# A change to a kernel

A Trainium2 kernel in raw Bass. Each change is traced through the code before it is run; then its result is given, and at the end why.

## The inputs

The reference program's inputs, by name, type and shape:

~~~text
x: float32 [6250, 512]
src: int32 [100000]
dst: int32 [100000]
L0_gnn_W_src: float32 [512, 512]
L0_gnn_b_src: float32 [512]
L0_gnn_W_dst: float32 [512, 512]
L0_gnn_b_dst: float32 [512]
L0_gnn_W_val: float32 [512, 512]
L0_gnn_b_val: float32 [512]
L0_gnn_attn_l: float32 [8, 64]
L0_gnn_attn_r: float32 [8, 64]
L0_ffn_Wr: float32 [512, 8]
L0_ffn_br: float32 [8]
L0_ffn_W1: float32 [8, 512, 256]
L0_ffn_b1: float32 [8, 256]
L0_ffn_W2: float32 [8, 256, 512]
L0_ffn_b2: float32 [8, 512]
~~~

## The kernel

This version passes the check below. Parts that the changes do not touch are left out, as marked.

~~~python
from contextlib import ExitStack
import concourse.bass as bass
from concourse import mybir
F32 = mybir.dt.float32
BF16 = mybir.dt.bfloat16
I32 = mybir.dt.int32
ALU = mybir.AluOpType
ACT = mybir.ActivationFunctionType
AX_X = mybir.AxisListType.X
RMAX = bass.bass_isa.ReduceOp.max
P = 128
N = 6250
E = 100000
D = 512
KC = D // P
H = 8
HD = D // H
NT = -(-N // P)
# ... lines 19 to 24 stand in the diff
Q = 8
WG = 4
# ... lines 27 to 29 left out
S = 4
SCH = 7
ROW = D + H
SUM = D + 3 * H
NX = 8
HID = 256
FT = NT + NX - 1
XROW = D + 2
NEG_SLOPE = 0.2
LN_EPS = 1e-5
BANK = 512
FAR = 1 << 20
assert STEPS == NWORD * WORD and NG == NPASS * Q and SCH * P >= STEPS + Q * G and EPAD >= E
class Chain:
    def __init__(self, eng, sem):
        self.eng, self.sem, self.n, self.made = eng, sem, 0, 0
    def __call__(self, ins):
        ins.then_inc(self.sem, 1)
        self.n, self.made = self.n + 1, self.made + 1
        self.eng.wait_ge(self.sem, self.n)
def wait(eng, sem, value):
    if not isinstance(value, int) or value > 0:
        eng.wait_ge(sem, value)
def looped(eng, chain, first, last, body):
    per, base, before = (chain.per, chain.n, chain.made) if chain else (0, 0, 0)
# ... lines 55 to 61 left out
def below(count):
    return lambda t: not isinstance(t, int) or t < count
def tiles(eng, chain, count, ring, step, straight=1):
    def one_pass(k):
        before = chain.made if chain else 0
        for r in range(ring):
            if not isinstance(k, int) or ring * k + r < count:
                step(ring * k + r, r, k)
        if chain and isinstance(k, int):
            chain.per = chain.made - before
    last = count // ring - 1
    for k in range(straight):
        one_pass(k)
    looped(eng, chain, straight, last, one_pass)
    for k in range(last, -(-count // ring)):
        one_pass(k)
def carry_wait(dve, c):
    dve.tensor_scalar(c.junk[:, 0:1], c.junk[:, 1:2], 1.0, None, ALU.mult)
def tensors(nc, ctx, tag):
    sb = lambda name, shape, dt=F32: ctx.enter_context(nc.sbuf_tensor(f"{tag}_{name}", shape, dt))
    ps = lambda name, shape, dt=F32: ctx.enter_context(nc.psum_tensor(f"{tag}_ps_{name}", shape, dt))
    sem = lambda name: ctx.enter_context(nc.semaphore(f"{tag}_{name}"))
    return sb, ps, sem
def constants(nc, c):
    with ExitStack() as ctx:
        _, _, sem = tensors(nc, ctx, "cst")
        made, ordered = sem("made"), sem("ordered")
        block = ctx.enter_context(nc.Block())
        @block.gpsimd
        def _(pool):
            pool.iota(c.lane_i[:, :], pattern=[[1, P]], base=0, channel_multiplier=0).then_inc(made, 1)
            pool.iota(c.part_i[:, :], pattern=[[0, 1]], base=0, channel_multiplier=1).then_inc(made, 1)
            pool.iota(c.step_i[:, :], pattern=[[P, SCH]], base=0, channel_multiplier=1).then_inc(made, 1)
            pool.iota(c.count_i[:, :], pattern=[[1, STEPS + 1]], base=0, channel_multiplier=0).then_inc(made, 1)
        @block.vector
        def _(dve):
            link = Chain(dve, ordered)
            dve.wait_ge(made, 4)
            dve.tensor_copy(c.step[:, :], c.step_i[:, :])
            dve.tensor_copy(c.count[:, :], c.count_i[:, :])
            dve.memset(c.ones[:, :], 1.0)
            dve.memset(c.zeros_bf[:, :], 0.0)
            dve.memset(c.junk[:, :], 0.0)
            dve.memset(c.eps[:, :], LN_EPS)
            link(dve.tensor_copy(c.lane[:, :], c.lane_i[:, :]))
# ... lines 107 to 121 stand in the diff
        std = sb("std", [P, 2, 1])
        rstd = sb("rstd", [P, 2, 1])
        xn = sb("xn", [P, 2, D])
        xT = sb("xT", [P, 2, D])
        row = sb("row", [P, 2, ROW])
# ... lines 127 to 133 stand in the diff
        transposed, copied, projected, row_ready = sem("transposed"), sem("copied"), sem("projected"), sem("row_ready")
        ordered = sem("ordered")
        exists = below(NT)
# ... lines 137 to 149 stand in the diff
                sp.dma_start(xt[0:n, r], x[bass.ds(i * P, n), :]).then_inc(x_in[r], 16)
            def store(i, s):
                sp.wait_ge(row_ready, i + 1)
                sp.dma_start(table[bass.ds(i * P, P), :], row[:, s]).then_inc(row_out[s], 16)
            def step(i, r, k):
                if exists(i + 3):
# ... lines 156 to 159 left out
            tiles(sp, None, NT, 4, step)
            sp.wait_ge(row_out[0], 16 * (NT // 2 + 1))
            sp.wait_ge(row_out[1], 16 * (NT // 2))
# ... lines 163 to 178 stand in the diff
                link(dve.bn_stats(stats[:, s], xt[:, r]))
                carry_wait(dve, c)
                dve.bn_aggr(mv[:, s], stats[:, s]).then_inc(moments, 1)
                dve.wait_ge(moments, i + 1)
                dve.wait_ge(std_ready, i + 1)
                link(dve.reciprocal(rstd[:, s], std[:, s]))
                wait(dve, transposed, i - 1)
                dve.tensor_scalar(xn[:, s], xt[:, r], mv[:, s, 0:1], rstd[:, s], ALU.subtract, ALU.mult).then_inc(xn_ready, 1)
            def evacuate(i, s, turn):
# ... lines 188 to 196 stand in the diff
                if exists(i + 2):
                    normalise(i + 2, (r + 2) % 4, k + (r + 2) // 4)
                evacuate(i, r % 2, 2 * k + r // 2)
            tiles(dve, link, NT, 4, step)
        @block.scalar
        def _(act):
            def root(i, s):
                act.wait_ge(moments, i + 1)
                act.activation(std[:, s], mv[:, s, 1:2], ACT.Sqrt, bias=c.eps[:, 0:1]).then_inc(std_ready, 1)
            def copy(i, s):
                act.wait_ge(transposed, i + 1)
                wait(act, projected, i - 1)
                act.copy(xT[:, s], ps_t[s][:, :]).then_inc(copied, 1)
            root(0, 0)
            copy(0, 0)
            root(1, 1)
            def step(i, r, k):
                if exists(i + 2):
                    root(i + 2, r % 2)
                if exists(i + 1):
                    copy(i + 1, (r + 1) % 2)
            tiles(act, None, NT, 4, step)
        @block.tensor
        def _(pe):
            def transpose(i, s):
                pe.wait_ge(xn_ready, i + 1)
                wait(pe, copied, i - 1)
                for k in range(KC):
                    ins = pe.transpose(ps_t[s][:, k * P:(k + 1) * P], xn[:, s, k * P:(k + 1) * P], c.ident[:, :])
                ins.then_inc(transposed, 1)
            def project(i, s):
# ... lines 228 to 256 stand in the diff
        tile_i = sb("tile_i", [P, SCH], I32)
        rows_i = sb("rows_i", [P, 2, SCH, P], I32)
        rows_f = sb("rows_f", [P, 2, SCH, P])
        passed = sb("passed", [NT, STEPS + 1])
        brow = sb("brow", [1, STEPS + 1])
# ... lines 262 to 272 stand in the diff
        ps_r = [ps(f"r{i}", [P, P]) for i in range(2)]
        pads_ready, padded, dst_in = sem("pads_ready"), sem("padded"), sem("dst_in")
        counted, summed, tiles_ready = sem("counted"), sem("summed"), sem("tiles_ready")
# ... lines 276 to 282 stand in the diff
            sp.dma_start(src_pad[0:E].rearrange("(a b) -> a b", b=800), src.rearrange("(a b) -> a b", b=800)).then_inc(padded, 16)
            sp.dma_start(dst_pad[0:E].rearrange("(a b) -> a b", b=800), dst.rearrange("(a b) -> a b", b=800)).then_inc(padded, 16)
            sp.wait_ge(pads_ready, 2)
# ... lines 286 to 299 stand in the diff
                    pool.indirect_dma_start(
                        out=rows_i[:, which, ch], out_offset=None, in_=pad_rows.rearrange("(t e) -> t e", e=P),
                        in_offset=bass.IndirectOffsetOnAxis(ap=tile_i[:, ch:ch + 1], axis=0)).then_inc(rows_in, 16)
            pool.wait_ge(rows_in, 16 * 2 * SCH)
# ... lines 304 to 329 stand in the diff
                                       accum_out=block_of[:, ch]))
            link(dve.tensor_tensor(tile_f[:, :], c.step[:, :], block_of[:, :, 0], ALU.subtract))
            link(dve.tensor_scalar(tile_f[:, :], tile_f[:, :], float(ET - 1), None, ALU.min))
            dve.tensor_copy(tile_i[:, :], tile_f[:, :]).then_inc(tiles_ready, 1)
            dve.tensor_scalar(passed[:, :], c.count[0:NT, :], lcol[:, 0:1], None, ALU.is_gt).then_inc(passed_ready, 1)
# ... lines 335 to 338 left out
            link(dve.tensor_tensor(flags, brow[:, 1:STEPS + 1], brow[:, 0:STEPS], ALU.subtract))
            link(dve.tensor_tensor(flag[:, :, :], flag[:, :, :], bits[:, :, :].broadcast_to([1, NWORD, WORD]), ALU.mult))
# ... lines 341 to 358 stand in the diff
            for ch in range(SCH):
                ins = dve.tensor_scalar(rows_f[:, 1, ch], rows_f[:, 1, ch], block_of[:, ch], None, ALU.subtract)
            link(ins)
            dve.engine_nop().then_inc(rows_ready, 1)
# ... lines 363 to 365 left out
                ch = n % SCH
                dve.tensor_copy(out[:, ch * P:(ch + 1) * P], ps_r[n % 2][:, :]).then_inc(kept, 1)
# ... lines 368 to 375 stand in the diff
                      start=True, stop=True).then_inc(brow_done, 1)
            pe.wait_ge(rows_ready, 1)
# ... lines 378 to 383 stand in the diff
        index = sb("index", [P, Q, G], I32)
        rows = sb("rows", [P, Q, G, ROW])
# ... lines 386 to 392 left out
        z2 = sb("z2", [P, S, G, H])
# ... lines 394 to 402 left out
        ps_den = ps("den", [P, 2 * BANK])
        indexed, gathered = sem("indexed"), [sem(f"gathered{q}") for q in range(Q)]
        hot_ready, hot_turned, hot_copied = sem("hot_ready"), sem("hot_turned"), sem("hot_copied")
        er_ready, logits_ready, weights_ready = sem("er_ready"), sem("logits_ready"), sem("weights_ready")
        messages_ready, summed = sem("messages_ready"), sem("summed")
# ... lines 408 to 410 left out
        ordered, filled = sem("ordered"), sem("filled")
        block = ctx.enter_context(nc.Block())
        @block.sync
        def _(sp):
            sp.sem_inc(out_free, 2)
            def store(b, s, turn):
                sp.wait_ge(block_read, b + 2)
                sp.dma_start(sums[bass.ds(b * P, P), :], out[:, s * SUM:(s + 1) * SUM]).then_inc(block_out[s], 16)
                sp.wait_ge(block_out[s], 16 * (turn + 1))
                sp.sem_inc(out_free, 1)
            with sp.Fori(0, NT // 2) as k:
                for s in range(2):
                    store(2 * k + s, s, k)
            store(NT - 1, 0, NT // 2)
        @block.gpsimd
        def _(pool):
            pool.memset(junk[:, :], 0.0).then_inc(filled, 1)
            pool.wait_ge(filled, 1)
            def gather(g, q):
                pool.wait_ge(indexed, g + 1)
                pool.tensor_tensor(junk[:, q:q + 1], junk[:, Q:Q + 1], junk[:, Q:Q + 1], ALU.add).then_inc(filled, 1)
                for j in range(G):
                    pool.indirect_dma_start(
                        out=rows[:, q, j], out_offset=None, in_=table,
                        in_offset=bass.IndirectOffsetOnAxis(ap=index[:, q, j:j + 1], axis=0)).then_inc(gathered[q], 16)
            def one_pass(k):
                for q in range(Q):
                    gather(Q * k + q, q)
            one_pass(0)
            looped(pool, None, 1, NPASS, one_pass)
            for g in range(NG, NG + 2):
                gather(g, g % Q)
        @block.vector
        def _(dve):
# ... lines 445 to 447 left out
            def hots(g, q):
                wait(dve, summed, g - Q + 1)
                for j in range(G):
                    ins = dve.tensor_scalar(hot16[:, q, j], lane16[:, :], c.step_dst[:, bass.ds(g * G + j, 1)], None, ALU.is_equal)
# ... lines 452 to 560 left out
        def _(pe):
# ... lines 562 to 567 left out
            def spread(g, b, e):
# ... lines 569 to 571 left out
                for j in range(G):
                    for part in range(3):
                        ins = pe.matmul(ps_er[e][:, j], hotT[:, b, j], stage[:, b, j, part], start=part == 0, stop=part == 2)
# ... lines 575 to 592 left out
            def accumulate(g, q):
# ... lines 594 to 597 left out
                with pe.If(((word >> (q % WG * G)) & (2 ** G - 1)) != 0):
                    for j in range(G):
                        with pe.If(((word >> (q % WG * G + j)) & 1) == 1):
# ... lines 601 to 605 left out
                            ins = open_block()
                            if j == G - 1:
                                ins.then_inc(summed, 1)
                        with pe.Else():
                            ins = step_products(q, j)
                            if j == G - 1:
                                ins.then_inc(summed, 1)
                with pe.Else():
                    for j in range(G):
                        ins = step_products(q, j)
                    ins.then_inc(summed, 1)
# ... lines 617 to 635 left out
def node_update_phase(nc, c, x, sums, x1_rows, Wr, br):
    with ExitStack() as ctx:
        sb, ps, sem = tensors(nc, ctx, "upd")
        wr = sb("wr", [P, KC, NX])
        brb = sb("brb", [P, NX])
        agg = sb("agg", [P, 4, SUM])
        xt = sb("xt", [P, 4, D])
# ... lines 643 to 649 stand in the diff
        xT = sb("xT", [P, 2, D])
        ps_t = [ps(f"t{i}", [P, D]) for i in range(2)]
        ps_r = [ps(f"r{i}", [P, NX]) for i in range(2)]
# ... lines 653 to 658 stand in the diff
        exists = below(NT)
        block = ctx.enter_context(nc.Block())
        @block.sync
        def _(sp):
            sp.dma_start(wr[:, :, :], Wr.rearrange("(k p) n -> p k n", p=P)).then_inc(weights_in, 16)
            sp.dma_start(brb[:, :], br.rearrange("(o n) -> o n", o=1).broadcast_to([P, NX])).then_inc(weights_in, 16)
            def load(i, r):
                wait(sp, added, i - 3)
                n = NLAST if isinstance(i, int) and i == NT - 1 else P
                sp.dma_start(agg[:, r], sums[bass.ds(i * P, P), :]).then_inc(tile_in[r], 16)
                sp.dma_start(xt[0:n, r], x[bass.ds(i * P, n), :]).then_inc(tile_in[r], 16)
            def store(i, s):
                sp.wait_ge(xn_ready, i + 1)
                sp.dma_start(x1_rows[bass.ds(i * P, P), :], row[:, s]).then_inc(row_out[s], 16)
            def step(i, r, k):
                if exists(i + 3):
# ... lines 675 to 677 left out
                load(i, i)
# ... lines 679 to 728 stand in the diff
                act.copy(xT[:, s], ps_t[s][:, :]).then_inc(copied, 1)
            root(0, 0)
            root(1, 1)
            copy(0, 0)
            def step(i, r, k):
                if exists(i + 2):
                    root(i + 2, r % 2)
                if exists(i + 1):
                    copy(i + 1, (r + 1) % 2)
            tiles(act, None, NT, 4, step)
        @block.tensor
        def _(pe):
            def transpose(i, s):
                pe.wait_ge(xn_ready, i + 1)
                wait(pe, copied, i - 1)
                for k in range(KC):
                    ins = pe.transpose(ps_t[s][:, k * P:(k + 1) * P], xn[:, s, k * P:(k + 1) * P], c.ident[:, :])
                ins.then_inc(transposed, 1)
            def route(i, s):
                pe.wait_ge(copied, i + 1)
                wait(pe, routes_read, i - 1)
                for k in range(KC):
                    ins = pe.matmul(ps_r[s][:, :], xT[:, s, k * P:(k + 1) * P], wr[:, k], start=k == 0, stop=k == KC - 1)
                ins.then_inc(routed, 1)
            pe.wait_ge(weights_in, 32)
            transpose(0, 0)
            def step(i, r, k):
                if exists(i + 1):
# ... lines 757 to 763 stand in the diff
        score = sb("score", [P, NT, NX])
# ... lines 765 to 769 left out
        tiles = sb("tiles", [P, NX])
        tiles_i = sb("tiles_i", [P, NX], I32)
# ... lines 772 to 786 left out
        ps_list = ps("list", [P, FT])
# ... lines 788 to 793 stand in the diff
        @block.vector
        def _(dve):
            link = Chain(dve, ordered)
            route = c.route[:, :].rearrange("p (t e) -> p t e", e=NX)
            dve.memset(zeros[:, :], 0.0)
            dve.tensor_scalar(beyond[:, :], c.part[:, :], float(NLAST), None, ALU.is_ge)
            link(dve.tensor_scalar(rank8[:, :], c.lane[:, 0:NX], -1.0, float(NX), ALU.mult, ALU.add))
            link(dve.tensor_reduce(best[:, :], route, AX_X, ALU.max))
# ... lines 802 to 807 left out
            dve.engine_nop().then_inc(chosen_ready, 1)
# ... lines 809 to 833 left out
            for t in range(NT):
                wait(dve, listed, t - 1)
# ... lines 836 to 846 left out
            link(dve.scalar_tensor_tensor(listed_f[:, 1], ps_list[:, :], -1.0, listed_f[:, 0], ALU.add, ALU.add))
            link(dve.tensor_copy(c.nodes[:, :], listed_f[:, 1]))
        @block.tensor
        def _(pe):
            pe.wait_ge(chosen_ready, 1)
            flat = chosen[:, :, :].rearrange("p t e -> p (t e)")
            pe.matmul(ps_in[:, :], c.upper[:, :], flat, start=True, stop=True)
            pe.matmul(ps_tot[:, :], c.ones[:, :], flat, start=True, stop=True).then_inc(counted, 1)
# ... lines 855 to 869 stand in the diff
        h = sb("h", [P, 2, HID])
        hT = sb("hT", [P, 2, HID])
        yo = sb("yo", [P, 2, D])
        ps_x = [ps(f"x{i}", [P, D]) for i in range(2)]
# ... lines 874 to 893 stand in the diff
                if t >= R:
                    pool.wait_ge(y_ready, t - R + 1)
                pool.indirect_dma_start(out=rows[:, t % R], out_offset=None, in_=x1_rows,
                                        in_offset=bass.IndirectOffsetOnAxis(ap=c.nodes[:, t:t + 1], axis=0)).then_inc(gathered[t % R], 16)
# ... lines 898 to 909 left out
        def _(dve):
            link = Chain(dve, ordered)
            def normalise(t, r, turn):
                dve.wait_ge(gathered[r], 16 * (turn + 1))
                wait(dve, x_turned, t - 1)
                dve.tensor_scalar(xn[:, r % 2], rows[:, r, 0:D], rows[:, r, D:D + 1], rows[:, r, D + 1:XROW],
                                  ALU.subtract, ALU.mult).then_inc(xn_ready, 1)
# ... lines 917 to 932 stand in the diff
            ahead = {}
            def step(t, r, k):
                if exists(t + 3):
# ... lines 936 to 947 left out
        def _(act):
            def copy(t, s):
                act.wait_ge(x_turned, t + 1)
                wait(act, h_done, t - 1)
                act.copy(xT[:, s], ps_x[s][:, :]).then_inc(xT_ready, 1)
            def relu(t, s):
                act.wait_ge(h_turned, t + 1)
                wait(act, y_done, t - 1)
                act.activation(hT[:, s], ps_t[:, s], ACT.Relu).then_inc(hT_ready, 1)
            copy(0, 0)
            copy(1, 1)
            def step(t, r, k):
                relu(t, r % 2)
                if exists(t + 2):
                    copy(t + 2, r % 2)
            tiles(act, None, FT, R, step)
        @block.tensor
        def _(pe):
            def turn_x(t, s):
                pe.wait_ge(xn_ready, t + 1)
                wait(pe, xT_ready, t - 1)
                for k in range(KC):
                    ins = pe.transpose(ps_x[s][:, k * P:(k + 1) * P], xn[:, s, k * P:(k + 1) * P], c.ident[:, :])
                ins.then_inc(x_turned, 1)
            def first(t, s, e):
# ... lines 973 to 979 stand in the diff
                pe.wait_ge(h_ready, t + 1)
                wait(pe, hT_ready, t - 1)
                for k in range(HC):
                    ins = pe.transpose(ps_t[:, s, k * P:(k + 1) * P], h[:, s, k * P:(k + 1) * P], c.ident[:, :])
                ins.then_inc(h_turned, 1)
            def second(t, s, e):
# ... lines 986 to 997 stand in the diff
            ahead = {}
            def step(t, r, k):
                turn_h(t, r % 2)
                if exists(t + 2):
# ... lines 1002 to 1012 left out
class Shared:
    def __init__(self, nc, ctx):
        sb = lambda name, shape, dt=F32: ctx.enter_context(nc.sbuf_tensor(name, shape, dt))
# ... lines 1016 to 1020 left out
        self.part = sb("part", [P, 1])
        self.step = sb("step", [P, SCH])
        self.count = sb("count", [P, STEPS + 1])
        self.ones = sb("ones", [P, P])
        self.zeros_bf = sb("zeros_bf", [P, D], BF16)
        self.junk = sb("junk", [1, 2])
        self.eps = sb("eps", [P, 1])
        self.ident = sb("ident", [P, P])
        self.upper = sb("upper", [P, P])
        self.logit = sb("logit", [P, NT * 2 * H])
        self.logit3 = sb("logit3", [P, (NT + 1) * 3 * 2 * H], BF16)
        self.step_src = sb("step_src", [P, SCH * P], I32)
        self.step_dst = sb("step_dst", [P, SCH * P])
        self.control = sb("control", [1, NWORD + 2], I32)
# ... lines 1035 to 1040 stand in the diff
    dst_pad = nc.dram_tensor("dst_pad", (EPAD,), I32).ap()
    sums = nc.dram_tensor("sums", (NT * P, SUM), F32).ap()
    x1_rows = nc.dram_tensor("x1_rows", (NT * P, XROW), F32).ap()
# ... lines 1044 to 1055 stand in the diff
    import numpy as np
    import concourse.bacc as bacc
# ... lines 1058 to 1067 left out
~~~

## The check

Each version is built for the chip and then run in the instruction-level simulator with its race detector on. The run must end, and the outputs must be finite and agree with the reference within bounds. A version can fail by a data race, a semaphore race, a deadlock, NaN or inf, wrong values, a read of memory that it has not written, or a refusal by the build. The simulator fills memory that was never written with NaN and refuses most reads of bytes that still belong to an earlier tile.

## Change 1, to the kernel above

~~~diff
--- before.py
+++ after.py
@@ -19,6 +19,7 @@
 NLAST = N - (NT - 1) * P
 ET = 784
 EPAD = ET * P
+FC = 7
 STEPS = ET + NT - 1
 G = 4
 NG = STEPS // G
@@ -107,15 +108,9 @@
             link(dve.tensor_copy(c.part[:, :], c.part_i[:, :]))
             dve.tensor_scalar(c.ident[:, :], c.lane[:, :], c.part[:, 0:1], None, ALU.is_equal)
             dve.tensor_scalar(c.upper[:, :], c.lane[:, :], c.part[:, 0:1], None, ALU.is_gt)
-def node_phase(nc, c, x, W_src, b_src, W_dst, b_dst, W_val, b_val, attn_l, attn_r, table):
+def node_phase(nc, c, w, x, table):
     with ExitStack() as ctx:
         sb, ps, sem = tensors(nc, ctx, "nod")
-        wval = sb("wval", [P, KC, D])
-        wlog = sb("wlog", [P, 2, KC, D])
-        attn = sb("attn", [P, 2, D])
-        bias = sb("bias", [P, 3, D])
-        wel = sb("wel", [P, KC, 2, H])
-        bel = sb("bel", [P, 2, H])
         xt = sb("xt", [P, 4, D])
         stats = sb("stats", [P, 2, 6])
         mv = sb("mv", [P, 2, 2])
@@ -127,7 +122,6 @@
         ps_t = [ps(f"t{i}", [P, D]) for i in range(2)]
         ps_v = [ps(f"v{i}", [P, D]) for i in range(2)]
         ps_e = [ps(f"e{i}", [P, 2 * H]) for i in range(2)]
-        weights_in, weights_ready = sem("weights_in"), sem("weights_ready")
         x_in = [sem(f"x_in{i}") for i in range(4)]
         row_out = [sem(f"row_out{i}") for i in range(2)]
         moments, std_ready, xn_ready = sem("moments"), sem("std_ready"), sem("xn_ready")
@@ -137,13 +131,6 @@
         block = ctx.enter_context(nc.Block())
         @block.sync
         def _(sp):
-            sp.dma_start(wval[:, :, :], W_val.rearrange("(k p) n -> p k n", p=P)).then_inc(weights_in, 16)
-            sp.dma_start(wlog[:, 0], W_src.rearrange("(k p) n -> p k n", p=P)).then_inc(weights_in, 16)
-            sp.dma_start(wlog[:, 1], W_dst.rearrange("(k p) n -> p k n", p=P)).then_inc(weights_in, 16)
-            for i, a in enumerate((attn_l, attn_r)):
-                sp.dma_start(attn[:, i], a.rearrange("(o h) f -> o (h f)", o=1).broadcast_to([P, D])).then_inc(weights_in, 16)
-            for i, b in enumerate((b_val, b_src, b_dst)):
-                sp.dma_start(bias[:, i], b.rearrange("(o n) -> o n", o=1).broadcast_to([P, D])).then_inc(weights_in, 16)
             def load(i, r):
                 wait(sp, xn_ready, i - 3)
                 n = NLAST if isinstance(i, int) and i == NT - 1 else P
@@ -163,16 +150,6 @@
         @block.vector
         def _(dve):
             link = Chain(dve, ordered)
-            dve.wait_ge(weights_in, 16 * 8)
-            for i in range(2):
-                for k in range(KC):
-                    link(dve.tensor_tensor(wlog[:, i, k], wlog[:, i, k], attn[:, i], ALU.mult))
-                link(dve.tensor_tensor(bias[:, 1 + i], bias[:, 1 + i], attn[:, i], ALU.mult))
-                for k in range(KC):
-                    link(dve.tensor_reduce(wel[:, k, i], wlog[:, i, k].rearrange("p (h f) -> p h f", h=H), AX_X, ALU.add))
-                ins = dve.tensor_reduce(bel[:, i], bias[:, 1 + i].rearrange("p (h f) -> p h f", h=H), AX_X, ALU.add)
-                link(ins)
-            dve.engine_nop().then_inc(weights_ready, 1)
             def normalise(i, r, turn):
                 s = r % 2
                 dve.wait_ge(x_in[r], 16 * (turn + 1))
@@ -188,9 +165,9 @@
                 dve.wait_ge(projected, i + 1)
                 wait(dve, row_out[s], 16 * turn)
                 link(dve.tensor_tensor(c.logit[:, bass.ds(i * 2 * H, 2 * H)], ps_e[s][:, :],
-                                       bel[:, :, :].rearrange("p a h -> p (a h)"), ALU.add))
+                                       w.bel[:, :, :].rearrange("p a h -> p (a h)"), ALU.add))
                 dve.tensor_scalar(row[:, s, D:ROW], c.logit[:, bass.ds(i * 2 * H, H)], 1.0, None, ALU.mult)
-                dve.tensor_tensor(row[:, s, 0:D], ps_v[s][:, :], bias[:, 0], ALU.add).then_inc(row_ready, 1)
+                dve.tensor_tensor(row[:, s, 0:D], ps_v[s][:, :], w.bias[:, 0], ALU.add).then_inc(row_ready, 1)
             normalise(0, 0, 0)
             normalise(1, 1, 0)
             def step(i, r, k):
@@ -228,29 +205,27 @@
                 pe.wait_ge(copied, i + 1)
                 wait(pe, row_ready, i - 1)
                 for k in range(KC):
-                    pe.matmul(ps_v[s][:, :], xT[:, s, k * P:(k + 1) * P], wval[:, k], start=k == 0, stop=k == KC - 1)
+                    pe.matmul(ps_v[s][:, :], xT[:, s, k * P:(k + 1) * P], w.wval[:, k], start=k == 0, stop=k == KC - 1)
                 for k in range(KC):
                     ins = pe.matmul(ps_e[s][:, :], xT[:, s, k * P:(k + 1) * P],
-                                    wel[:, k].rearrange("p a h -> p (a h)"), start=k == 0, stop=k == KC - 1)
+                                    w.wel[:, k].rearrange("p a h -> p (a h)"), start=k == 0, stop=k == KC - 1)
                 ins.then_inc(projected, 1)
-            pe.wait_ge(weights_ready, 1)
             transpose(0, 0)
             def step(i, r, k):
                 if exists(i + 1):
                     transpose(i + 1, (r + 1) % 2)
                 project(i, r % 2)
             tiles(pe, None, NT, 4, step)
-def edge_phase(nc, c, src, dst, src_pad, dst_pad):
+def edge_phase(nc, c, w, src, dst, W_src, b_src, W_dst, b_dst, W_val, b_val, attn_l, attn_r, src_pad, dst_pad):
     with ExitStack() as ctx:
         sb, ps, sem = tensors(nc, ctx, "edg")
         pad = sb("pad", [1, 2, EPAD - E], I32)
-        dst_i = sb("dst_i", [P, ET], I32)
-        dst_f = sb("dst_f", [P, ET])
-        below = sb("below", [P, NT, 1])
-        scratch = sb("scratch", [P, ET])
-        last_i = sb("last_i", [P, NT], I32)
+        dst_i = sb("dst_i", [ET // FC, FC, P], I32)
+        firsts = sb("firsts", [ET // FC, FC])
+        ends = sb("ends", [P, NT])
+        starts = sb("starts", [ET // FC, FC, NT])
+        scratch = sb("scratch", [P, NT])
         last = sb("last", [P, NT])
-        lcol_i = sb("lcol_i", [NT, 1], I32)
         lcol = sb("lcol", [NT, 1])
         block_of = sb("block_of", [P, SCH, 1])
         tile_f = sb("tile_f", [P, SCH])
@@ -262,11 +237,6 @@
         bits = sb("bits", [1, 1, WORD])
         flag = sb("flag", [1, NWORD, WORD])
         word = sb("word", [1, NWORD])
-        top = sb("top", [P, 2, H])
-        gtop = sb("gtop", [P, 2, H])
-        z = sb("z", [P, NT, H])
-        z2 = sb("z2", [P, NT, H])
-        rest = sb("rest", [P, NT * 2 * H])
         ps_c = ps("c", [P, NT])
         ps_l = ps("l", [NT, 1])
         ps_b = ps("b", [1, 2, 512])
@@ -276,7 +246,7 @@
         rows_in, rows_ready = sem("rows_in"), sem("rows_ready")
         passed_ready, brow_done = sem("passed_ready"), sem("brow_done")
         turned, kept, ordered = sem("turned"), sem("kept"), sem("ordered")
-        tops_ready, tops_all = sem("tops_ready"), sem("tops_all")
+        weights_in = sem("weights_in")
         block = ctx.enter_context(nc.Block())
         @block.sync
         def _(sp):
@@ -286,14 +256,18 @@
             sp.dma_start(src_pad[E:EPAD].rearrange("(o n) -> o n", o=1), pad[:, 0]).then_inc(padded, 16)
             sp.dma_start(dst_pad[E:EPAD].rearrange("(o n) -> o n", o=1), pad[:, 1]).then_inc(padded, 16)
             sp.wait_ge(padded, 64)
-            sp.dma_start(dst_i[:, :], dst_pad.rearrange("(p n) -> p n", p=P)).then_inc(dst_in, 16)
+            sp.dma_start(dst_i[:, :, :], dst_pad.rearrange("(p j e) -> p j e", j=FC, e=P)).then_inc(dst_in, 16)
+            sp.dma_start(w.wval[:, :, :], W_val.rearrange("(k p) n -> p k n", p=P)).then_inc(weights_in, 16)
+            sp.dma_start(w.wlog[:, 0], W_src.rearrange("(k p) n -> p k n", p=P)).then_inc(weights_in, 16)
+            sp.dma_start(w.wlog[:, 1], W_dst.rearrange("(k p) n -> p k n", p=P)).then_inc(weights_in, 16)
+            for i, a in enumerate((attn_l, attn_r)):
+                sp.dma_start(w.attn[:, i], a.rearrange("(o h) f -> o (h f)", o=1).broadcast_to([P, D])).then_inc(weights_in, 16)
+            for i, b in enumerate((b_val, b_src, b_dst)):
+                sp.dma_start(w.bias[:, i], b.rearrange("(o n) -> o n", o=1).broadcast_to([P, D])).then_inc(weights_in, 16)
         @block.gpsimd
         def _(pool):
             pool.memset(pad[:, 0], 0).then_inc(pads_ready, 1)
             pool.memset(pad[:, 1], FAR).then_inc(pads_ready, 1)
-            pool.wait_ge(tops_ready, 2)
-            pool.partition_all_reduce(gtop[:, :, :].rearrange("p a h -> p (a h)"),
-                                      top[:, :, :].rearrange("p a h -> p (a h)"), P, RMAX).then_inc(tops_all, 1)
             pool.wait_ge(tiles_ready, 1)
             for which, pad_rows in enumerate((src_pad, dst_pad)):
                 for ch in range(SCH):
@@ -304,26 +278,19 @@
         @block.vector
         def _(dve):
             link = Chain(dve, ordered)
-            el = c.logit[:, :].rearrange("p (t a h) -> p t a h", a=2, h=H)
-            link(dve.tensor_reduce(top[:, 0], el[:, :, 0].rearrange("p t h -> p h t"), AX_X, ALU.max))
-            link(dve.tensor_scalar(z[:, :, :], el[:, :, 0], -1.0, None, ALU.mult))
-            dve.tensor_reduce(top[:, 1], z[:, :, :].rearrange("p t h -> p h t"), AX_X, ALU.max).then_inc(tops_ready, 2)
-            dve.wait_ge(tops_ready, 2)
+            link(dve.tensor_scalar(ends[:, :], c.count[:, 0:NT], float(P), float(P), ALU.mult, ALU.add))
+            link(dve.memset(ends[:, NT - 1:NT], float(2 * FAR)))
             for j in range(WORD):
                 dve.memset(bits[:, :, j:j + 1], float(1 << j))
             dve.wait_ge(dst_in, 16)
-            link(dve.tensor_copy(dst_f[:, :], dst_i[:, :]))
-            for b in range(NT):
-                end = float(P * (b + 1)) if b < NT - 1 else float(2 * FAR)
-                link(dve.tensor_scalar(scratch[:, :], dst_f[:, :], end, 0.0, ALU.is_lt, ALU.add, accum_out=below[:, b]))
+            link(dve.tensor_copy(firsts[:, :], dst_i[:, :, 0]))
+            for j in range(FC):
+                ins = dve.tensor_scalar(starts[:, j], ends[0:ET // FC, :], firsts[:, j:j + 1], None, ALU.is_gt)
+            link(ins)
             dve.engine_nop().then_inc(counted, 1)
             dve.wait_ge(summed, 1)
-            for n, ints, out, add in ((ps_c[:, :], last_i[:, :], last[:, :], c.count[:, 0:NT]),
-                                      (ps_l[:, :], lcol_i[:, :], lcol[:, :], c.part[0:NT, 0:1])):
+            for n, out, add in ((ps_c[:, :], last[:, :], c.count[:, 0:NT]), (ps_l[:, :], lcol[:, :], c.part[0:NT, 0:1])):
                 link(dve.tensor_scalar(out, n, -1.0, 0.0, ALU.add, ALU.max))
-                link(dve.tensor_copy(ints, out))
-                link(dve.tensor_scalar(ints, ints, 7, None, ALU.arith_shift_right))
-                link(dve.tensor_copy(out, ints))
                 link(dve.tensor_tensor(out, out, add, ALU.add))
             for ch in range(SCH):
                 link(dve.tensor_scalar(scratch[:, 0:NT], last[:, :], c.step[:, ch:ch + 1], 0.0, ALU.is_lt, ALU.add,
@@ -341,18 +308,17 @@
             link(dve.tensor_reduce(word[:, :], flag[:, :, :], AX_X, ALU.add))
             dve.memset(c.control[:, NWORD:], 0)
             link(dve.tensor_copy(c.control[:, 0:NWORD], word[:, :]))
-            dve.wait_ge(tops_all, 1)
-            shift = el[:, :, 0]
-            link(dve.tensor_tensor(z[:, :, :], el[:, :, 1], gtop[:, 0:1].broadcast_to([P, NT, H]), ALU.add))
-            link(dve.scalar_tensor_tensor(shift, z[:, :, :], NEG_SLOPE, z[:, :, :], ALU.mult, ALU.max))
-            link(dve.tensor_copy(rest[:, :], c.logit[:, :]))
-            rests = rest[:, :].rearrange("p (t l) -> p t l", t=NT)
-            parts = c.logit3[:, 0:NT * 6 * H].rearrange("p (t a l) -> p t a l", t=NT, a=3)
-            dve.memset(c.logit3[:, NT * 6 * H:], 0.0)
-            for part in range(3):
-                link(dve.tensor_copy(parts[:, :, part], rests))
-                if part < 2:
-                    link(dve.tensor_tensor(rests, rests, parts[:, :, part], ALU.subtract))
+            dve.wait_ge(weights_in, 16 * 8)
+            for i in range(2):
+                for k in range(KC):
+                    dve.tensor_tensor(w.wlog[:, i, k], w.wlog[:, i, k], w.attn[:, i], ALU.mult)
+                ins = dve.tensor_tensor(w.bias[:, 1 + i], w.bias[:, 1 + i], w.attn[:, i], ALU.mult)
+            link(ins)
+            for i in range(2):
+                for k in range(KC):
+                    dve.tensor_reduce(w.wel[:, k, i], w.wlog[:, i, k].rearrange("p (h f) -> p h f", h=H), AX_X, ALU.add)
+                ins = dve.tensor_reduce(w.bel[:, i], w.bias[:, 1 + i].rearrange("p (h f) -> p h f", h=H), AX_X, ALU.add)
+            link(ins)
             dve.wait_ge(rows_in, 16 * 2 * SCH)
             link(dve.tensor_copy(rows_f[:, :, :, :], rows_i[:, :, :, :]))
             link(dve.tensor_scalar(block_of[:, :, :], block_of[:, :, :], float(P), None, ALU.mult))
@@ -368,8 +334,11 @@
         @block.tensor
         def _(pe):
             pe.wait_ge(counted, 1)
-            pe.matmul(ps_c[:, :], c.ones[:, :], below[:, :, 0], start=True, stop=True)
-            pe.matmul(ps_l[:, :], below[:, :, 0], c.ones[:, 0:1], start=True, stop=True).then_inc(summed, 1)
+            for j in range(FC):
+                pe.matmul(ps_c[:, :], c.ones[0:ET // FC, :], starts[:, j], start=j == 0, stop=j == FC - 1)
+            for j in range(FC):
+                ins = pe.matmul(ps_l[:, :], starts[:, j], c.ones[0:ET // FC, 0:1], start=j == 0, stop=j == FC - 1)
+            ins.then_inc(summed, 1)
             pe.wait_ge(passed_ready, 1)
             pe.matmul(ps_b[:, 0, :], c.ones[0:NT, 0:1], passed[:, 0:512], start=True, stop=True)
             pe.matmul(ps_b[:, 1, 0:STEPS + 1 - 512], c.ones[0:NT, 0:1], passed[:, 512:STEPS + 1],
@@ -378,6 +347,36 @@
             for n in range(2 * SCH):
                 wait(pe, kept, n - 1)
                 pe.transpose(ps_r[n % 2][:, :], rows_f[:, n // SCH, n % SCH], c.ident[:, :]).then_inc(turned, 1)
+def shift_phase(nc, c):
+    with ExitStack() as ctx:
+        sb, _, sem = tensors(nc, ctx, "shi")
+        top = sb("top", [P, H])
+        gtop = sb("gtop", [P, H])
+        z = sb("z", [P, NT, H])
+        rest = sb("rest", [P, NT * 2 * H])
+        top_ready, top_all, ordered = sem("top_ready"), sem("top_all"), sem("ordered")
+        block = ctx.enter_context(nc.Block())
+        @block.gpsimd
+        def _(pool):
+            pool.wait_ge(top_ready, 1)
+            pool.partition_all_reduce(gtop[:, :], top[:, :], P, RMAX).then_inc(top_all, 1)
+        @block.vector
+        def _(dve):
+            link = Chain(dve, ordered)
+            el = c.logit[:, :].rearrange("p (t a h) -> p t a h", a=2, h=H)
+            dve.tensor_reduce(top[:, :], el[:, :, 0].rearrange("p t h -> p h t"), AX_X, ALU.max).then_inc(top_ready, 1)
+            dve.wait_ge(top_all, 1)
+            shift = el[:, :, 0]
+            link(dve.tensor_tensor(z[:, :, :], el[:, :, 1], gtop[:, :].unsqueeze(1).broadcast_to([P, NT, H]), ALU.add))
+            link(dve.scalar_tensor_tensor(shift, z[:, :, :], NEG_SLOPE, z[:, :, :], ALU.mult, ALU.max))
+            link(dve.tensor_copy(rest[:, :], c.logit[:, :]))
+            rests = rest[:, :].rearrange("p (t l) -> p t l", t=NT)
+            parts = c.logit3[:, 0:NT * 6 * H].rearrange("p (t a l) -> p t a l", t=NT, a=3)
+            dve.memset(c.logit3[:, NT * 6 * H:], 0.0)
+            for part in range(3):
+                link(dve.tensor_copy(parts[:, :, part], rests))
+                if part < 2:
+                    link(dve.tensor_tensor(rests, rests, parts[:, :, part], ALU.subtract))
 def message_phase(nc, c, table, sums):
     with ExitStack() as ctx:
         sb, ps, sem = tensors(nc, ctx, "msg")
@@ -643,7 +642,6 @@
         den = sb("den", [P, 2, H])
         rst = sb("rst", [P, 2, D])
         stats = sb("stats", [P, 2, 6])
-        mv = sb("mv", [P, 2, 2])
         std = sb("std", [P, 2, 1])
         row = sb("row", [P, 2, XROW])
         xn = sb("xn", [P, 2, D])
@@ -653,6 +651,7 @@
         weights_in = sem("weights_in")
         tile_in = [sem(f"tile_in{i}") for i in range(4)]
         row_out = [sem(f"row_out{i}") for i in range(2)]
+        den_ready, averaged = sem("den_ready"), sem("averaged")
         added, moments, std_ready, xn_ready = sem("added"), sem("moments"), sem("std_ready"), sem("xn_ready")
         transposed, copied, routed, routes_read, ordered = (sem("transposed"), sem("copied"), sem("routed"),
                                                             sem("routes_read"), sem("ordered"))
@@ -679,50 +678,64 @@
             tiles(sp, None, NT, 4, step)
             sp.wait_ge(row_out[0], 16 * (NT // 2 + 1))
             sp.wait_ge(row_out[1], 16 * (NT // 2))
+        @block.gpsimd
+        def _(pool):
+            def average(i, r, k):
+                s = r % 2
+                pool.wait_ge(den_ready, i + 1)
+                wait(pool, added, i - 1)
+                pool.tensor_tensor(rst[:, s].rearrange("p (h f) -> p h f", h=H),
+                                   agg[:, r, 0:D].rearrange("p (h f) -> p h f", h=H),
+                                   den[:, s].unsqueeze(2).broadcast_to([P, H, HD]), ALU.mult).then_inc(averaged, 1)
+            tiles(pool, None, NT, 4, average)
         @block.vector
         def _(dve):
             link = Chain(dve, ordered)
             dve.wait_ge(weights_in, 32)
-            def update(i, r, k):
-                s, turn = r % 2, 2 * k + r // 2
+            def denominator(i, r, k):
+                s = r % 2
                 dve.wait_ge(tile_in[r], 32 * (k + 1))
                 link(dve.tensor_reduce(den[:, s], agg[:, r, D:SUM].rearrange("p (a h) -> p h a", a=3), AX_X, ALU.add))
                 link(dve.tensor_scalar(den[:, s], den[:, s], 1e-16, None, ALU.max))
-                link(dve.reciprocal(den[:, s], den[:, s]))
-                link(dve.tensor_tensor(rst[:, s].rearrange("p (h f) -> p h f", h=H),
-                                       agg[:, r, 0:D].rearrange("p (h f) -> p h f", h=H),
-                                       den[:, s].unsqueeze(2).broadcast_to([P, H, HD]), ALU.mult))
+                dve.reciprocal(den[:, s], den[:, s]).then_inc(den_ready, 1)
+            def add(i, r, k):
+                s, turn = r % 2, 2 * k + r // 2
+                dve.wait_ge(averaged, i + 1)
                 wait(dve, row_out[s], 16 * turn)
                 dve.tensor_tensor(row[:, s, 0:D], xt[:, r], rst[:, s], ALU.add).then_inc(added, 1)
                 dve.wait_ge(added, i + 1)
                 link(dve.bn_stats(stats[:, s], row[:, s, 0:D]))
                 carry_wait(dve, c)
-                dve.bn_aggr(mv[:, s], stats[:, s]).then_inc(moments, 1)
+                dve.bn_aggr(row[:, s, D:XROW], stats[:, s]).then_inc(moments, 1)
             def normalise(i, s):
                 dve.wait_ge(std_ready, i + 1)
-                dve.tensor_copy(row[:, s, D:D + 1], mv[:, s, 0:1])
                 link(dve.reciprocal(row[:, s, D + 1:XROW], std[:, s]))
                 wait(dve, transposed, i - 1)
-                dve.tensor_scalar(xn[:, s], row[:, s, 0:D], mv[:, s, 0:1], row[:, s, D + 1:XROW],
+                dve.tensor_scalar(xn[:, s], row[:, s, 0:D], row[:, s, D:D + 1], row[:, s, D + 1:XROW],
                                   ALU.subtract, ALU.mult).then_inc(xn_ready, 1)
             def keep_routes(i, s):
                 dve.wait_ge(routed, i + 1)
                 dve.tensor_tensor(c.route[:, bass.ds(i * NX, NX)], ps_r[s][:, :], brb[:, :], ALU.add).then_inc(routes_read, 1)
-            update(0, 0, 0)
-            update(1, 1, 0)
+            denominator(0, 0, 0)
+            denominator(1, 1, 0)
+            add(0, 0, 0)
+            denominator(2, 2, 0)
+            add(1, 1, 0)
             normalise(0, 0)
             def step(i, r, k):
                 if exists(i + 1):
                     normalise(i + 1, (r + 1) % 2)
+                if exists(i + 3):
+                    denominator(i + 3, (r + 3) % 4, k + (r + 3) // 4)
                 if exists(i + 2):
-                    update(i + 2, (r + 2) % 4, k + (r + 2) // 4)
+                    add(i + 2, (r + 2) % 4, k + (r + 2) // 4)
                 keep_routes(i, r % 2)
             tiles(dve, link, NT, 4, step)
         @block.scalar
         def _(act):
             def root(i, s):
                 act.wait_ge(moments, i + 1)
-                act.activation(std[:, s], mv[:, s, 1:2], ACT.Sqrt, bias=c.eps[:, 0:1]).then_inc(std_ready, 1)
+                act.activation(std[:, s], row[:, s, D + 1:XROW], ACT.Sqrt, bias=c.eps[:, 0:1]).then_inc(std_ready, 1)
             def copy(i, s):
                 act.wait_ge(transposed, i + 1)
                 wait(act, routed, i - 1)
@@ -757,7 +770,7 @@
                     transpose(i + 1, (r + 1) % 2)
                 route(i, r % 2)
             tiles(pe, None, NT, 4, step)
-def route_phase(nc, c):
+def route_phase(nc, c, f, W1, b1, W2, b2):
     with ExitStack() as ctx:
         sb, ps, sem = tensors(nc, ctx, "rou")
         best = sb("best", [P, NT])
@@ -788,6 +801,13 @@
         made, ordered, chosen_ready, counted = sem("made"), sem("ordered"), sem("chosen_ready"), sem("counted")
         placed, listed = sem("placed"), sem("listed")
         block = ctx.enter_context(nc.Block())
+        @block.sync
+        def _(sp):
+            sp.dma_start(f.b1b[:, :], b1.rearrange("(o e) n -> o (e n)", o=1).broadcast_to([P, NX * HID])).then_inc(f.loaded, 16)
+            sp.dma_start(f.b2b[:, :], b2.rearrange("(o e) n -> o (e n)", o=1).broadcast_to([P, NX * D])).then_inc(f.loaded, 16)
+            for e in range(NX):
+                sp.dma_start(f.w1[:, :, e * HID:(e + 1) * HID], W1[e].rearrange("(k p) n -> p k n", p=P)).then_inc(f.loaded, 16)
+                sp.dma_start(f.w2[:, :, e * D:(e + 1) * D], W2[e].rearrange("(k p) n -> p k n", p=P)).then_inc(f.loaded, 16)
         @block.gpsimd
         def _(pool):
             pool.iota(node_i[:, :], pattern=[[P, NT]], base=1, channel_multiplier=1).then_inc(made, 1)
@@ -855,15 +875,11 @@
             for t in range(NT):
                 pe.wait_ge(placed, t + 1)
                 pe.matmul(ps_list[:, :], place[:, t % 2], value[:, t % 2], start=t == 0, stop=t == NT - 1).then_inc(listed, 1)
-def ffn_phase(nc, c, x1_rows, W1, b1, W2, b2, y):
+def ffn_phase(nc, c, f, x1_rows, y):
     R = 8
     HC = HID // P
     with ExitStack() as ctx:
         sb, ps, sem = tensors(nc, ctx, "ffn")
-        w1 = sb("w1", [P, KC, NX * HID])
-        w2 = sb("w2", [P, HC, NX * D])
-        b1b = sb("b1b", [P, NX * HID])
-        b2b = sb("b2b", [P, NX * D])
         rows = sb("rows", [P, R, XROW])
         xn = sb("xn", [P, 2, D])
         xT = sb("xT", [P, 2, D])
@@ -874,20 +890,12 @@
         ps_h = ps("h", [P, 2, HID])
         ps_t = ps("t", [P, 2, HID])
         ps_y = [ps(f"y{i}", [P, D]) for i in range(2)]
-        w_in = sem("w_in")
         gathered = [sem(f"gathered{i}") for i in range(R)]
         y_out = [sem(f"y_out{i}") for i in range(2)]
         xn_ready, x_turned, xT_ready, h_done, h_ready = sem("xn_ready"), sem("x_turned"), sem("xT_ready"), sem("h_done"), sem("h_ready")
         h_turned, hT_ready, y_done, y_ready, ordered = sem("h_turned"), sem("hT_ready"), sem("y_done"), sem("y_ready"), sem("ordered")
         block = ctx.enter_context(nc.Block())
         exists = below(FT)
-        @block.sync
-        def _(sp):
-            sp.dma_start(b1b[:, :], b1.rearrange("(o e) n -> o (e n)", o=1).broadcast_to([P, NX * HID])).then_inc(w_in, 16)
-            sp.dma_start(b2b[:, :], b2.rearrange("(o e) n -> o (e n)", o=1).broadcast_to([P, NX * D])).then_inc(w_in, 16)
-            for e in range(NX):
-                sp.dma_start(w1[:, :, e * HID:(e + 1) * HID], W1[e].rearrange("(k p) n -> p k n", p=P)).then_inc(w_in, 16)
-                sp.dma_start(w2[:, :, e * D:(e + 1) * D], W2[e].rearrange("(k p) n -> p k n", p=P)).then_inc(w_in, 16)
         @block.gpsimd
         def _(pool):
             def gather(t):
@@ -917,16 +925,16 @@
             def hidden(t, s, e):
                 dve.wait_ge(h_done, t + 1)
                 wait(dve, h_turned, t - 1)
-                dve.tensor_tensor(h[:, s], ps_h[:, s], b1b[:, bass.ds(e * HID, HID)], ALU.add).then_inc(h_ready, 1)
+                dve.tensor_tensor(h[:, s], ps_h[:, s], f.b1b[:, bass.ds(e * HID, HID)], ALU.add).then_inc(h_ready, 1)
             def result(t, r, e, turn):
                 s = r % 2
                 dve.wait_ge(y_done, t + 1)
                 wait(dve, y_out[s], 16 * turn)
-                link(dve.tensor_tensor(yo[:, s], ps_y[s][:, :], b2b[:, bass.ds(e * D, D)], ALU.add))
+                link(dve.tensor_tensor(yo[:, s], ps_y[s][:, :], f.b2b[:, bass.ds(e * D, D)], ALU.add))
                 dve.tensor_tensor(yo[:, s], yo[:, s], rows[:, r, 0:D], ALU.add).then_inc(y_ready, 1)
             def expert(t):
                 return dve.value_load(c.expert[0:1, bass.ds(t, 1)], min_val=0, max_val=NX - 1)
-            dve.wait_ge(w_in, 16 * (2 + 2 * NX))
+            dve.wait_ge(f.loaded, 16 * (2 + 2 * NX))
             for t in range(3):
                 normalise(t, t, 0)
             hidden(0, 0, expert(0))
@@ -973,7 +981,7 @@
                 pe.wait_ge(xT_ready, t + 1)
                 wait(pe, h_ready, t - 1)
                 for k in range(KC):
-                    ins = pe.matmul(ps_h[:, s], xT[:, s, k * P:(k + 1) * P], w1[:, k, bass.ds(e * HID, HID)],
+                    ins = pe.matmul(ps_h[:, s], xT[:, s, k * P:(k + 1) * P], f.w1[:, k, bass.ds(e * HID, HID)],
                                     start=k == 0, stop=k == KC - 1)
                 ins.then_inc(h_done, 1)
             def turn_h(t, s):
@@ -986,12 +994,12 @@
                 pe.wait_ge(hT_ready, t + 1)
                 wait(pe, y_ready, t - 1)
                 for k in range(HC):
-                    ins = pe.matmul(ps_y[s][:, :], hT[:, s, k * P:(k + 1) * P], w2[:, k, bass.ds(e * D, D)],
+                    ins = pe.matmul(ps_y[s][:, :], hT[:, s, k * P:(k + 1) * P], f.w2[:, k, bass.ds(e * D, D)],
                                     start=k == 0, stop=k == HC - 1)
                 ins.then_inc(y_done, 1)
             def expert(t):
                 return pe.value_load(c.expert[0:1, bass.ds(t, 1)], min_val=0, max_val=NX - 1)
-            pe.wait_ge(w_in, 16 * (2 + 2 * NX))
+            pe.wait_ge(f.loaded, 16 * (2 + 2 * NX))
             turn_x(0, 0)
             turn_x(1, 1)
             first(0, 0, expert(0))
@@ -1035,6 +1043,23 @@
         self.route = sb("route", [P, NT * NX])
         self.nodes = sb("nodes", [P, FT], I32)
         self.expert = sb("expert", [1, FT], I32)
+class ProjectionWeights:
+    def __init__(self, nc, ctx):
+        sb = lambda name, shape: ctx.enter_context(nc.sbuf_tensor(name, shape, F32))
+        self.wval = sb("wval", [P, KC, D])
+        self.wlog = sb("wlog", [P, 2, KC, D])
+        self.attn = sb("attn", [P, 2, D])
+        self.bias = sb("bias", [P, 3, D])
+        self.wel = sb("wel", [P, KC, 2, H])
+        self.bel = sb("bel", [P, 2, H])
+class FfnWeights:
+    def __init__(self, nc, ctx):
+        sb = lambda name, shape: ctx.enter_context(nc.sbuf_tensor(name, shape, F32))
+        self.w1 = sb("w1", [P, KC, NX * HID])
+        self.w2 = sb("w2", [P, HID // P, NX * D])
+        self.b1b = sb("b1b", [P, NX * HID])
+        self.b2b = sb("b2b", [P, NX * D])
+        self.loaded = ctx.enter_context(nc.semaphore("ffn_weights_loaded"))
 def gnn_ffn(nc, x, src, dst, W_src, b_src, W_dst, b_dst, W_val, b_val, attn_l, attn_r, Wr, br, W1, b1, W2, b2, y):
     table = nc.dram_tensor("node_table", (NT * P, ROW), F32).ap()
     src_pad = nc.dram_tensor("src_pad", (EPAD,), I32).ap()
@@ -1044,12 +1069,16 @@
     with ExitStack() as ctx:
         c = Shared(nc, ctx)
         constants(nc, c)
-        node_phase(nc, c, x, W_src, b_src, W_dst, b_dst, W_val, b_val, attn_l, attn_r, table)
-        edge_phase(nc, c, src, dst, src_pad, dst_pad)
+        with ExitStack() as projections:
+            w = ProjectionWeights(nc, projections)
+            edge_phase(nc, c, w, src, dst, W_src, b_src, W_dst, b_dst, W_val, b_val, attn_l, attn_r, src_pad, dst_pad)
+            node_phase(nc, c, w, x, table)
+        shift_phase(nc, c)
         message_phase(nc, c, table, sums)
         node_update_phase(nc, c, x, sums, x1_rows, Wr, br)
-        route_phase(nc, c)
-        ffn_phase(nc, c, x1_rows, W1, b1, W2, b2, y)
+        f = FfnWeights(nc, ctx)
+        route_phase(nc, c, f, W1, b1, W2, b2)
+        ffn_phase(nc, c, f, x1_rows, y)
 _INS = ["x", "src", "dst"] + ["L0_gnn_" + n for n in ("W_src", "b_src", "W_dst", "b_dst", "W_val", "b_val", "attn_l", "attn_r")] \
     + ["L0_ffn_" + n for n in ("Wr", "br", "W1", "b1", "W2", "b2")]
 def kernel(**inputs):
~~~

### Trace

1. Hunks in order.
- `FC = 7` is new.
- `node_phase` loses its weight tensors, their eight DMAs, `weights_in`/`weights_ready` and the `wel`/`bel` arithmetic; it reads `w.*`.
- `edge_phase` takes `w`, replaces the per-edge counting (`dst_f`, `below`, shifts) with `firsts`, `ends`, `starts`, shrinks `scratch`, loads the weights and computes `wel`/`bel`; its logit work goes.
- `shift_phase` is new and holds that logit work.
- `node_update_phase` gains a Pool block `average` with `den_ready`, `averaged`; `update` splits into `denominator` and `add`; `mv` becomes two columns of `row`.
- `route_phase` loads the FFN weights on `f.loaded`; `ffn_phase` reads `f.*`.
- The phases run as edge, node, shift, message, update, route, ffn.

2. Counting shapes. 784/7 = 112 partitions; `dst_pad.rearrange("(p j e) -> p j e", j=FC, e=P)` gives [112, 7, 128], matching `dst_i`. Tile number is 7p+j, and `firsts[p, j]` is its first dst. `starts[:, j]` takes `ends[0:112, :]` [112, 49] with a [112, 1] scalar from partition 0. All start in the same quadrant. The operands are legal.

3. Are the counts equal to the old ones? Old: last = (edges below end − 1) >> 7, floored at 0. New: (tiles whose first dst is below end) − 1, floored at 0. With sorted dst, which the old shift also presupposed, 128 edges below end gives old 0 and new 1−1 = 0; 129 gives old 1, new 2−1 = 1; none gives 0 both ways. Tiles 782 and 783 begin with `FAR`; for block 48 the end is `2 * FAR`, so all 784 count and last = 783, as before. The 0/1 sums are exact. `ends[b]` = 128b+128, and its last column is rewritten after a link. Values agree.

4. PE side. `ps_c` is [128, 49] from `c.ones[0:112, :]` and `starts[:, j]`; `ps_l` is [49, 1]. The seven-step `ps_c` group ends before the `ps_l` group starts, so the Trainium skill's PSUM warning about two open groups with `first_mm` in one bank is not met. `summed` sits on the last matmul, and matmuls complete in order. `counted` comes after `link(ins)`, and the link waits for the last of seven DVE instructions in a FIFO queue, so `starts` is complete.

5. Who writes the constants the first phase reads? `c.count` and `c.ones` are written in `constants` before `link(... c.lane ...)`, which waits. `c.ident` is written at the end of that block, and its first reader is a PE transpose behind `rows_ready`, an increment DVE makes much later on the same queue. That closes.

6. Weights. The DMAs on `weights_in` are 1+2+2+3 = 8, and DVE waits `16 * 8`, the full sum, so no partial count can pass. The products write disjoint slices `wlog[:, i, k]` and `bias[:, 1 + i]` in place, with no reader among them; `link(ins)` follows, then the reductions, then a link. `wval` is covered by the same wait. DVE reaches the wait after `brow_done` work; SP issues the weights without waiting on DVE, and Pool waits only `tiles_ready`, incremented earlier. No cycle. In `node_phase` the removed `pe.wait_ge(weights_ready, 1)` goes with its removed increment; `w` outlives both phases.

7. `shift_phase`. `top` reduces `el[:, :, 0]` before `top_ready`; Pool waits 1 and increments `top_all`; DVE waits it before reading `gtop`. `gtop[:, :].unsqueeze(1).broadcast_to([P, NT, H])` equals the former `gtop[:, 0:1]` broadcast. The overwritten `shift` slice was read by the reduction that Pool waited for. `c.logit` is filled by node's linked additions for all 49 tiles. The dropped `top[:, 1]` had no printed reader after the reduction.

8. Update: is `den` rewritten while Pool reads it? Prologue: denominators 0 and 1 fill slots 0 and 1; `add(0)` waits `averaged` ≥ 1; denominator(2) then writes slot 0, read only by average(0). `add(1)` waits 2; step 0 writes slot 1 with denominator(3). Middle, i = 20: denominator(23) writes slot 1, last read by average(21); `add(21)` in step 19 waited for `averaged` ≥ 22. Every rewrite is ordered.

9. `rst` and `agg`. average(i) waits `added` ≥ i−1, so add(i−2) has read `rst[s]`. For i = 2 that is 1, already made by `add(0)`. `agg[:, r]` reaches Pool through DVE's `tile_in` wait and then `den_ready`. SP's load(i) waits `added` ≥ i−3, so add(i−4), and before it average(i−4), is finished. Pool touches no PSUM. Consecutive averages read nothing another Pool instruction wrote, so the skill's warning on unsynchronised Q7 cores does not bite.

10. Can these waits form a cycle? Step 0: `normalise(1)` needs root(1), already issued. denominator(3) needs load(3): `added` ≥ 0. `add(2)` needs average(2): `den_ready` 3, `added` 1, both made, and `row_out[0]` 16, from store(0), which needs `xn_ready` 1, made in the prologue. `keep_routes(0)` needs copy(0), before root(2)'s copy on ACT. In general step i, load(i+3) needs only add(i−1), and store(i) only normalise(i) from step i−1, so either order of the unprinted lines of SP's `step` progresses. The prologue loads are partly left out.

11. Loop ends. `last` = 49//4 − 1 = 11; symbolic passes end at i = 43, touching tile 46. Straight passes: i = 45 makes denominator(48) with slot (1+3)%4 = 0, turn 11+1 = 12, waiting 32·13; tile 48 is slot 0's thirteenth. i = 46 skips denominator and does add(48) with row turn 24: 16·24 on `row_out[0]`, tiles 0 to 46. Pool runs 49 averages. Links per step are uniform at four, so `chain.per` is 16 in every looped pass.

12. `row` in place of `mv`. `bn_aggr` writes [P, 2] at `D:XROW`, after `row_out`. ACT reads column D+1, then `std_ready`; only then does reciprocal overwrite it, linked before `tensor_scalar` reads it. Column D is ordered through `moments` and `std_ready`. store(i) waits `xn_ready`. std[s] is rewritten by root(i+2) after `moments` i+3, which follows normalise(i) on DVE. All ordered.

13. FFN weights. 2+16 DMAs give 288; DVE and PE both wait `16 * (2 + 2 * NX)` on `f.loaded`. `f` takes 32+32+8+16 = 88 KiB, outlives route, and beside it route's printed tensors are small. The readers in `hidden`, `result`, `first`, `second` stand after the waits.

14. Weighing. No fault was met. The riskiest access is Pool's read of `den[:, s]` and `agg[:, r]`, closed by `dve.wait_ge(averaged, i + 1)` in `add` ahead of the next denominator of that slot and by `added` for loads. The forecast is a pass, with residual risk in left-out lines.

Verdict before the run: it passes the check (chance of passing: 89 in 100).

### Result

The version passed the check.

## Why change 1 passed

A near version failed with a semaphore race:

~~~text
SemaphoreRace: DVE (I-228) waits for semaphore $115 edg_weights_in >= 112, which can be met by SP (I-94) (incremented it to 16), SP (I-95) (incremented it to 32), SP (I-96) (incremented it to 48), SP (I-97) (incremented it to 64), SP (I-98) (incremented it to 80), SP (I-99) (incremented it to 96), SP (I-100) (incremented it to 112) and also by SP (I-95) (incremented it to 32), SP (I-96) (incremented it to 48), SP (I-97) (incremented it to 64), SP (I-98) (incremented it to 80), SP (I-99) (incremented it to 96), SP (I-100) (incremented it to 112), SP (I-101) (incremented it to 128): on hardware the wait may pass after either.
~~~

From that version to this one:

~~~diff
--- before.py
+++ after.py
@@ -309,5 +309,5 @@
             dve.memset(c.control[:, NWORD:], 0)
             link(dve.tensor_copy(c.control[:, 0:NWORD], word[:, :]))
-            dve.wait_ge(weights_in, 16 * 7)
+            dve.wait_ge(weights_in, 16 * 8)
             for i in range(2):
                 for k in range(KC):
~~~

The easiest place to break is the moved weight load. In `edge_phase` SP issues eight DMAs that each add 16 to `weights_in`: one for `wval`, two for `wlog`, two for `attn`, three for `bias`. DVE then multiplies `wlog` and `bias` in place behind `dve.wait_ge(weights_in, 16 * 8)`. The threshold 128 is the sum of all increments, so only all eight completions can meet it.

The near version differs only in `16 * 7`, which is 112. Its message says the wait of DVE (I-228) can be met by SP (I-94) to (I-100), and also by (I-95) to (I-101): two different sets of seven out of the eight, so the wait does not say which transfer is missing. By issue order I-101 would likely be the last `bias` row, for `b_dst`, which the code multiplies and reduces into `bel`.

The rule is in the message, and the DMA page supports it: completion is not FIFO per issuing engine, and an intermediate value does not tell which bytes have landed. On a chip, a product could therefore read a row before its data (not run).

The other new order, Pool's `average` against DVE, holds by `pool.wait_ge(den_ready, i + 1)`, `dve.wait_ge(averaged, i + 1)` and `wait(pool, added, i - 1)`.

The trace in hindsight. The forecast was right. Step 6 decided it: it counted 1+2+2+3 = 8 and said "the full sum, so no partial count can pass", which is what the near version breaks. Step 11 is right in "Links per step are uniform at four, so `chain.per` is 16 in every looped pass": the printed calls link twice in `denominator`, once in `add` and once in `normalise`, which is four, but `carry_wait` and `keep_routes` link nothing, so 4·4 = 16 is right for looped passes; the straight tail, which that sentence does not cover, has two links at i = 46 and none at i = 48. Step 6 is inexact in "Pool waits only `tiles_ready`": Pool also has `pool.wait_ge(rows_in, 16 * 2 * SCH)`, but that waits for its own gathers and closes no cycle. Step 10 leaned on SP's left-out prologue and `step` lines, and step 13 on partly unprinted route tensors; the pass settles both for the simulator and build.

To carry over. When DMA loads and their wait move to another phase, count the DMAs on that semaphore and check that the wait asks for the full sum before any of the loaded data is used, or that it counts every DMA whose data is used after it and each increment it leaves out is ordered after the wait or after the increments it counts.
